# Filler matmuls in the segment-sum path of the graph hop phases

A Trainium2 kernel in raw Bass, reviewed for correctness before it was run.

## The reference

~~~python
import numpy as np
import jax
import jax.numpy as jnp
def _softmax(x, axis=-1):
    return jax.nn.softmax(x, axis=axis)
def _gelu(x):
    return jax.nn.gelu(x, approximate=True)
def _silu(x):
    return jax.nn.silu(x)
def _sigmoid(x):
    return jax.nn.sigmoid(x)
def _layernorm(x, axis=-1, eps=1e-05):
    m = jnp.mean(x, axis=axis, keepdims=True)
    v = jnp.var(x, axis=axis, keepdims=True)
    return (x - m) / jnp.sqrt(v + eps)
def _scatter_add(tgt, idx, src, axis=0):
    return tgt.at[idx].add(src)
def _segment_sum(src, seg, n):
    return jax.ops.segment_sum(src, seg, n)
kernel_name = 'mk_gnn_preln_d4_gnn_r64_cc0146'
def setup_inputs(seed: int=0):
    np.random.seed(seed)
    _w = jnp.asarray
    def _rec_inputs():
        import jax
        import jax.numpy as jnp
        _gk = jax.random.key(seed)
        x = -0.0001079 + 1 * jax.random.normal(jax.random.fold_in(_gk, 1), (100000, 64), jnp.float32)
        src = jax.random.randint(jax.random.fold_in(_gk, 2), (50000,), 0, 100000, jnp.int32)
        dst = jnp.minimum((100000 * jax.random.uniform(jax.random.fold_in(_gk, 3), (50000,)) ** 2.0).astype(jnp.int32), 99999)
        _o = jnp.argsort(dst, stable=True)
        src = src[_o]
        dst = dst[_o]
        edge_attr_32 = -8.62073e-06 + 0.999901 * jax.random.normal(jax.random.fold_in(_gk, 11), (50000, 32), jnp.float32)
        return (x, src, dst, edge_attr_32)
    x, src, dst, edge_attr_32 = _rec_inputs()
    def _L0_gnn_setup():
        import jax, jax.numpy as jnp
        import numpy as np
        NUM_NODES = 50000
        EMBED_DIM = 64
        NUM_EDGES = 1250000
        NUM_LAYERS = 3
        key = jax.random.key(seed)
        k1, k2 = jax.random.split(key)
        edge_index = jax.random.randint(k1, (2, NUM_EDGES), 0, NUM_NODES, dtype=jnp.int64) if jax.config.read('jax_enable_x64') else jax.random.randint(k1, (2, NUM_EDGES), 0, NUM_NODES, dtype=jnp.int32)
        embedding_weight = jax.random.normal(k2, (NUM_NODES, EMBED_DIM), dtype=jnp.float32)
        return {'edge_index': edge_index, 'embedding_weight': embedding_weight}
    _L0_gnn_all = _L0_gnn_setup()
    _L0_gnn_in = {k: v for k, v in _L0_gnn_all.items() if k in ()}
    del _L0_gnn_all
    def _L1_gnn_setup():
        import jax, jax.numpy as jnp
        import numpy as np
        N_NODES = 100000
        N_EDGES = 15625
        NODE_DIM = 64
        EDGE_DIM = 32
        EPS = 1e-05
        SLOPE = 0.1
        def _mlp2(v, W1, b1, W2, b2):
            h = jax.nn.leaky_relu(v @ W1 + b1, negative_slope=SLOPE)
            return h @ W2 + b2
        key = jax.random.key(seed)
        ks = jax.random.split(key, 8)
        s = 0.05
        return {'x': jax.random.normal(ks[0], (N_NODES, NODE_DIM), dtype=jnp.float32), 'edge_attr': jax.random.normal(ks[1], (N_EDGES, EDGE_DIM), dtype=jnp.float32), 'W1n': jax.random.normal(ks[2], (NODE_DIM, 2 * NODE_DIM), dtype=jnp.float32) * s, 'b1n': jnp.zeros((2 * NODE_DIM,), dtype=jnp.float32), 'W2n': jax.random.normal(ks[3], (2 * NODE_DIM, NODE_DIM), dtype=jnp.float32) * s, 'b2n': jnp.zeros((NODE_DIM,), dtype=jnp.float32), 'W1e': jax.random.normal(ks[4], (EDGE_DIM, NODE_DIM), dtype=jnp.float32) * s, 'b1e': jnp.zeros((NODE_DIM,), dtype=jnp.float32), 'W2e': jax.random.normal(ks[5], (NODE_DIM, NODE_DIM), dtype=jnp.float32) * s, 'b2e': jnp.zeros((NODE_DIM,), dtype=jnp.float32), 'res_w': jnp.ones((1,), dtype=jnp.float32), 'dp_scale': jnp.ones((1,), dtype=jnp.float32), 'gamma': jnp.ones((NODE_DIM,), dtype=jnp.float32), 'beta': jnp.zeros((NODE_DIM,), dtype=jnp.float32), 'edge_index': jax.random.randint(ks[6], (2, N_EDGES), 0, N_NODES, dtype=jnp.int64) if jax.config.jax_enable_x64 else jax.random.randint(ks[6], (2, N_EDGES), 0, N_NODES, dtype=jnp.int32)}
    _L1_gnn_all = _L1_gnn_setup()
    _L1_gnn_in = {k: v for k, v in _L1_gnn_all.items() if k in ('W1n', 'b1n', 'W2n', 'b2n', 'W1e', 'b1e', 'W2e', 'b2e', 'res_w', 'dp_scale', 'gamma', 'beta')}
    del _L1_gnn_all
    def _L2_gnn_setup():
        import jax, jax.numpy as jnp
        import numpy as np
        NUM_NODES = 100000
        EMBED_DIM = 64
        NUM_LAYERS = 3
        NUM_EDGES = 50000
        def _lightgcn_embedding(emb, edge_index):
            n = emb.shape[0]
            src, dst = (edge_index[0], edge_index[1])
            deg = jax.ops.segment_sum(jnp.ones(src.shape[0], dtype=emb.dtype), dst, num_segments=n)
            deg_inv_sqrt = jnp.where(deg > 0, jax.lax.rsqrt(jnp.maximum(deg, 1.0)), 0.0)
            w = deg_inv_sqrt[src] * deg_inv_sqrt[dst]
            x = emb
            out = emb
            for _ in range(NUM_LAYERS):
                x = jax.ops.segment_sum(w[:, None] * x[src], dst, num_segments=n)
                out = out + x
            return out / (NUM_LAYERS + 1)
        key = jax.random.key(seed)
        k_emb, k_edge = jax.random.split(key)
        emb = jax.random.normal(k_emb, (NUM_NODES, EMBED_DIM), dtype=jnp.float32) * 0.1
        edge_index = jax.random.randint(k_edge, (2, NUM_EDGES), 0, NUM_NODES, dtype=jnp.int64)
        return {'emb': emb, 'edge_index': edge_index}
    _L2_gnn_all = _L2_gnn_setup()
    _L2_gnn_in = {k: v for k, v in _L2_gnn_all.items() if k in ()}
    del _L2_gnn_all
    def _L3_gnn_setup():
        import jax, jax.numpy as jnp
        import numpy as np
        NUM_USERS = 100000
        NUM_MOVIES = 50000
        NUM_NODES = NUM_USERS + NUM_MOVIES
        EMB_DIM = 64
        N_LAYERS = 3
        N_EDGES = 62500
        key = jax.random.key(seed)
        k_e, k_w = jax.random.split(key)
        edge_index = jax.random.randint(k_e, (2, N_EDGES), 0, NUM_NODES, dtype=jnp.int64 if jax.config.jax_enable_x64 else jnp.int32)
        emb_weight = jax.random.normal(k_w, (NUM_NODES, EMB_DIM), dtype=jnp.float32)
        return {'edge_index': edge_index, 'emb_weight': emb_weight}
    _L3_gnn_all = _L3_gnn_setup()
    _L3_gnn_in = {k: v for k, v in _L3_gnn_all.items() if k in ()}
    del _L3_gnn_all
    return {'x': x, 'src': src, 'dst': dst, 'edge_attr_32': edge_attr_32, 'L1_gnn_W1n': _L1_gnn_in['W1n'], 'L1_gnn_b1n': _L1_gnn_in['b1n'], 'L1_gnn_W2n': _L1_gnn_in['W2n'], 'L1_gnn_b2n': _L1_gnn_in['b2n'], 'L1_gnn_W1e': _L1_gnn_in['W1e'], 'L1_gnn_b1e': _L1_gnn_in['b1e'], 'L1_gnn_W2e': _L1_gnn_in['W2e'], 'L1_gnn_b2e': _L1_gnn_in['b2e'], 'L1_gnn_res_w': _L1_gnn_in['res_w'], 'L1_gnn_dp_scale': _L1_gnn_in['dp_scale'], 'L1_gnn_gamma': _L1_gnn_in['gamma'], 'L1_gnn_beta': _L1_gnn_in['beta']}
def reference(x, src, dst, edge_attr_32, L1_gnn_W1n, L1_gnn_b1n, L1_gnn_W2n, L1_gnn_b2n, L1_gnn_W1e, L1_gnn_b1e, L1_gnn_W2e, L1_gnn_b2e, L1_gnn_res_w, L1_gnn_dp_scale, L1_gnn_gamma, L1_gnn_beta):
    import jax
    import jax.numpy as jnp
    def _L0_gnn_ref(edge_index, embedding_weight):
        import jax, jax.numpy as jnp
        import numpy as np
        NUM_NODES = 50000
        EMBED_DIM = 64
        NUM_EDGES = 1250000
        NUM_LAYERS = 3
        row, col = (edge_index[0], edge_index[1])
        n = embedding_weight.shape[0]
        deg = jax.ops.segment_sum(jnp.ones_like(row, dtype=embedding_weight.dtype), row, num_segments=n)
        deg_inv_sqrt = jnp.where(deg > 0, jax.lax.rsqrt(jnp.maximum(deg, 1.0)) * jnp.where(deg > 0, 1.0, 0.0) + jax.lax.rsqrt(jnp.maximum(deg, 1.0)) * 0.0, 0.0)
        deg_inv_sqrt = jnp.where(deg > 0, jax.lax.rsqrt(jnp.maximum(deg, 1.0)), 0.0)
        x = embedding_weight
        acc = x
        for _ in range(NUM_LAYERS):
            m = deg_inv_sqrt[row][:, None] * x[col]
            x = jax.ops.segment_sum(m, row, num_segments=n) * deg_inv_sqrt[:, None]
            acc = acc + x
        return acc / (NUM_LAYERS + 1)
    def _L1_gnn_ref(x, edge_attr, W1n, b1n, W2n, b2n, W1e, b1e, W2e, b2e, res_w, dp_scale, gamma, beta, edge_index):
        import jax, jax.numpy as jnp
        import numpy as np
        N_NODES = 100000
        N_EDGES = 15625
        NODE_DIM = 64
        EDGE_DIM = 32
        EPS = 1e-05
        SLOPE = 0.1
        def _mlp2(v, W1, b1, W2, b2):
            h = jax.nn.leaky_relu(v @ W1 + b1, negative_slope=SLOPE)
            return h @ W2 + b2
        num_nodes = x.shape[0]
        x_t = _mlp2(x, W1n, b1n, W2n, b2n)
        e_t = _mlp2(edge_attr, W1e, b1e, W2e, b2e)
        src, dst = (edge_index[0], edge_index[1])
        msgs = x_t[src] * e_t * dp_scale
        aggregated = jax.ops.segment_sum(msgs, dst, num_segments=num_nodes)
        out = x + aggregated * res_w
        mu = jnp.mean(out, axis=-1, keepdims=True)
        var = jnp.mean(jnp.square(out - mu), axis=-1, keepdims=True)
        return (out - mu) * jax.lax.rsqrt(var + EPS) * gamma + beta
    def _L2_gnn_ref(emb, edge_index):
        import jax, jax.numpy as jnp
        import numpy as np
        NUM_NODES = 100000
        EMBED_DIM = 64
        NUM_LAYERS = 3
        NUM_EDGES = 50000
        def _lightgcn_embedding(emb, edge_index):
            n = emb.shape[0]
            src, dst = (edge_index[0], edge_index[1])
            deg = jax.ops.segment_sum(jnp.ones(src.shape[0], dtype=emb.dtype), dst, num_segments=n)
            deg_inv_sqrt = jnp.where(deg > 0, jax.lax.rsqrt(jnp.maximum(deg, 1.0)), 0.0)
            w = deg_inv_sqrt[src] * deg_inv_sqrt[dst]
            x = emb
            out = emb
            for _ in range(NUM_LAYERS):
                x = jax.ops.segment_sum(w[:, None] * x[src], dst, num_segments=n)
                out = out + x
            return out / (NUM_LAYERS + 1)
        return _lightgcn_embedding(emb, edge_index)
    def _L3_gnn_ref(edge_index, emb_weight):
        import jax, jax.numpy as jnp
        import numpy as np
        NUM_USERS = 100000
        NUM_MOVIES = 50000
        NUM_NODES = NUM_USERS + NUM_MOVIES
        EMB_DIM = 64
        N_LAYERS = 3
        N_EDGES = 62500
        row, col = (edge_index[0], edge_index[1])
        num_nodes = emb_weight.shape[0]
        deg = jax.ops.segment_sum(jnp.ones_like(col, dtype=emb_weight.dtype), col, num_segments=num_nodes)
        deg_inv_sqrt = jnp.where(deg > 0, jax.lax.rsqrt(jnp.maximum(deg, 1.0)), 0.0)
        deg_inv_sqrt = jnp.where(deg > 0, deg ** (-0.5), 0.0)
        norm = deg_inv_sqrt[row] * deg_inv_sqrt[col]
        embs = emb_weight
        acc = emb_weight
        for _ in range(N_LAYERS):
            msgs = norm[:, None] * embs[row]
            embs = jax.ops.segment_sum(msgs, col, num_segments=num_nodes)
            acc = acc + embs
        return acc / (N_LAYERS + 1)
    edge_index = jnp.stack([src, dst])
    h = jnp.maximum(_layernorm(x, axis=-1), 0.0)
    x = x + _L0_gnn_ref(edge_index, h)
    h = jnp.maximum(_layernorm(x, axis=-1), 0.0)
    x = x + _L1_gnn_ref(h, edge_attr_32, L1_gnn_W1n, L1_gnn_b1n, L1_gnn_W2n, L1_gnn_b2n, L1_gnn_W1e, L1_gnn_b1e, L1_gnn_W2e, L1_gnn_b2e, L1_gnn_res_w, L1_gnn_dp_scale, L1_gnn_gamma, L1_gnn_beta, edge_index)
    h = jnp.maximum(_layernorm(x, axis=-1), 0.0)
    x = x + _L2_gnn_ref(h, edge_index)
    h = jnp.maximum(_layernorm(x, axis=-1), 0.0)
    x = x + _L3_gnn_ref(edge_index, h)
    return x
_drawn_inputs = setup_inputs
def setup_inputs(seed=0):
    import zlib
    import numpy as np
    out = dict(_drawn_inputs(seed))
    spreads = {'L1_gnn_b1n': (0.0, 0.8),
     'L1_gnn_b2n': (0.0, 0.659),
     'L1_gnn_b1e': (0.0, 2.0),
     'L1_gnn_b2e': (0.0, 2.0),
     'L1_gnn_gamma': (1.0, 0.2),
     'L1_gnn_beta': (0.0, 0.1)}
    factors = {'edge_attr_32': 8.0,
     'L1_gnn_W1n': 8.0,
     'L1_gnn_W2n': 5.483,
     'L1_gnn_W1e': 8.0,
     'L1_gnn_W2e': 7.024}
    for name, (base, spread) in spreads.items():
        noise = np.random.default_rng([zlib.crc32(name.encode()), seed]).standard_normal(out[name].shape)
        drawn = base * np.exp(spread * noise) if base else spread * noise
        out[name] = jnp.asarray(drawn.astype(out[name].dtype))
    for name, factor in factors.items():
        out[name] = (out[name] * factor).astype(out[name].dtype)
    return out
~~~

## The kernel before

This version passed the check below.

Parts that the change does not touch are left out, as marked.

~~~python
from contextlib import ExitStack
import concourse.bass as bass
from concourse import mybir
F32 = mybir.dt.float32
F16 = mybir.dt.float16
I32 = mybir.dt.int32
ALU = mybir.AluOpType
ACT = mybir.ActivationFunctionType
AX_X = mybir.AxisListType.X
P = 128
C = 64
CE = 32
N = 100000
E0 = 50000
T = 392
E = T * P
NC = 784
NP = NC * P
PADKEY = NP - 1
G = 7
NG = T // G
GC = G * C
NLO = 256
NHI = NP // NLO
ZROW = E
TROWS = E + P
SKIP = float(1 << 20)
EPS = 1e-5
SLOPE = 0.1
TB = 98
NTB = T // TB
DCH = 28
NDC = NC // DCH
DW = 8 + C
assert NG % 2 == 0 and NDC * DCH == NC and NTB * TB == T
class Phase:
    def __init__(self, nc, ctx):
        self.nc, self.ctx, self.sets, self.n, self.kept = nc, ctx, ([], []), -1, {}
        self.names, self.previous = {}, 0
# ... lines 40 to 43 left out
    def sem(self, name):
        if name not in self.names:
            pool, k = self.sets[self.n % 2], len(self.names)
            if k == len(pool):
                pool.append(self.ctx.enter_context(self.nc.semaphore(f"phase{self.n % 2}_{k}")))
            self.names[name] = pool[k]
        return self.names[name]
    def landed(self, name, total):
        if name not in self.kept:
            self.kept[name] = Landed(self.ctx.enter_context(self.nc.semaphore(name)))
# ... lines 54 to 57 left out
class Landed:
    def __init__(self, sem):
        self.sem, self.at, self.end = sem, 0, 0
    def next(self, total):
# ... lines 62 to 67 left out
class Chain:
    def __init__(self, eng, sem, base=0):
        self.eng, self.sem, self.base, self.n = eng, sem, base, 0
    def do(self, ins):
        ins.then_inc(self.sem, 1)
        self.n += 1
    def wait(self):
        self.eng.wait_ge(self.sem, self.base + self.n)
def turns(eng, n, body, last_apart=False):
    body(0)
    with eng.Fori(1, n - last_apart) as i:
# ... lines 79 to 87 left out
def program(nc, x, src, dst, attr_t, w1n, b1n, w2n, b2n, w1e, b1e, w2e, b2e, res_w, dp_scale, gamma, beta, out):
    with ExitStack() as ctx:
        def sb(name, shape, dt=F32):
            return ctx.enter_context(nc.sbuf_tensor(name, shape, dt))
        def psum(name, shape):
            return ctx.enter_context(nc.psum_tensor(name, shape, F32))
        def dram(name, shape):
            return nc.dram_tensor(name, shape, F32).ap()
        ph = Phase(nc, ctx)
        lowrow = [nc.dram_tensor(f"lowrow{a}", [E], F16).ap() for a in range(2)]
# ... lines 98 to 122 left out
        TS = T + 2 * G
# ... lines 124 to 131 left out
        def lend(*shape, dt=F32):
# ... lines 133 to 139 left out
            if dt != F32:
                a = a.bitcast(dt)
            if len(shape) == 2:
                a = a.rearrange("p (a b) -> p a b", a=shape[0])
            if len(shape) == 3:
                a = a.rearrange("p (a b c) -> p a b c", a=shape[0], b=shape[1])
            return a
# ... lines 147 to 152 left out
        WORK = 14600
        work = sb("work", [P, WORK])
        cursor = [0]
        def take(*shape, dt=F32, parts=P, first=0):
# ... lines 157 to 162 left out
            if dt != F32:
                a = a.bitcast(dt)
            if len(shape) == 2:
                a = a.rearrange("p (a b) -> p a b", a=shape[0])
            if len(shape) == 3:
                a = a.rearrange("p (a b c) -> p a b c", a=shape[0], b=shape[1])
            return a
        bank = [psum(f"bank{k}", [P, 512]) for k in range(8)]
        class Norm:
            def __init__(self, name, n):
                self.n = n
                self.s_var, self.s_root, self.s_shift, self.s_out = (
# ... lines 175 to 194 left out
            STEPS = 7
# ... lines 196 to 214 left out
        def keys():
# ... lines 216 to 227 left out
            with nc.Block() as block:
# ... lines 229 to 262 left out
                def _(dve):
                    dve.wait_ge(s_iota, 2)
                    nc.vector.tensor_copy(steps16[:], whole)
                    nc.vector.tensor_copy(lane_col[:], lane)
                    dve.wait_ge(s_in, 32)
# ... lines 268 to 272 left out
                    dve.wait_ge(s_const, 6)
                    nc.vector.tensor_copy(strict16[:], strict[:])
                    for a in range(2):
                        dve.wait_ge(s_turn, 2 * NTB * (a + 1))
# ... lines 277 to 289 left out
                    dve.wait_ge(s_col, 9)
                @block.tensor
                def _(pe):
                    pe.wait_ge(s_conv, 3)
                    pe.wait_ge(s_const, 6)
                    for a in range(2):
                        for j, rows in enumerate((rowf, rowl)):
                            for b in range(NTB):
                                nc.tensor.transpose(bank[2 * a + j][:, b * TB:(b + 1) * TB],
                                                    rows[:, a, b * P:(b + 1) * P], ident[0:TB, 0:TB]
                                                    ).then_inc(s_turn, 1)
        def tables():
# ... lines 302 to 314 left out
            with nc.Block() as block:
# ... lines 316 to 328 left out
                def _(dve):
                    def hot(i, b, a, n):
                        if reused(i, b, 1):
                            dve.wait_ge(s_used, n - 1)
                        for k in range(G):
                            t = bass.ds((i * 2 + b) * G + k, 1)
                            nc.vector.tensor_scalar(low_hot[a][:, k, :], steps16[:, 0:NLO], low_col[:, a, t], None,
                                                    ALU.is_equal)
                            ins = nc.vector.tensor_scalar(high_hot[a][:, k, :], steps16[:], high_col[:, a, t], None,
                                                          ALU.is_equal)
                        ins.then_inc(s_hot, 1)
# ... lines 340 to 368 left out
                    assert c.n == 20, c.n
                @block.tensor
                def _(pe):
                    def add_up(i, b, a, n):
                        pe.wait_ge(s_hot, n + 1)
                        for k in range(G):
                            for h in range(2):
                                first = not reused(i, b, 1) and k == 0
                                ins = nc.tensor.matmul(bank[2 * a + h][:, 0:NHI], low_hot[a][:, k, h * P:(h + 1) * P],
                                                       high_hot[a][:, k, :], start=first, stop=k == G - 1,
                                                       skip_group_check=True)
                        ins.then_inc(s_used, 1)
                    turns(pe, NG // 2, turn_of(add_up))
                    pe.wait_ge(s_dve, 4)
                    for a in range(2):
                        for k in range(2):
                            ins = nc.tensor.matmul(bank[4 + a][:, 0:NHI], ones[:], cnt[:, a, k * NHI:(k + 1) * NHI],
                                                   start=k == 0, stop=k == 1)
                    ins.then_inc(s_pe, 1)
                    for a in range(2):
                        nc.tensor.matmul(bank[a][:, 0:NHI], strict[:], cnt[:, a, 0:NHI], start=True, stop=True)
                        nc.tensor.matmul(bank[6 + a][:, 0:NHI], strict[:], cnt[:, a, NHI:NC], start=True, stop=False)
                        ins = nc.tensor.matmul(bank[6 + a][:, 0:NHI], ones[:], cnt[:, a, 0:NHI], start=False, stop=True)
                    ins.then_inc(s_pe, 1)
        def ranks():
# ... lines 394 to 406 left out
            XB = 4
# ... lines 408 to 412 left out
            with nc.Block() as block:
# ... lines 414 to 434 left out
                def _(act):
# ... lines 436 to 442 left out
                    for a in range(2):
                        fours(act, a, split)
                @block.tensor
                def _(pe):
                    def group(a, i, b, g):
# ... lines 448 to 451 left out
                        for k in range(G):
                            for h in range(2):
                                ins = nc.tensor.matmul(bank[2 * a + h][:, 0:NHI], low_hot[b % 2][:, k, h * P:(h + 1) * P],
                                                       high_hot[b % 2][:, k, :], start=not later_group and k == 0,
                                                       stop=k == G - 1, skip_group_check=True)
                        ins.then_inc(s_sum[a], 1)
                        for k in range(G):
# ... lines 459 to 463 left out
                            for j in range(k + 1):
                                ins = nc.tensor.matmul(x[:, 0:NHI], same[b % 2][j][:, (k - j) * P:(k - j + 1) * P],
                                                       high_hot[b % 2][:, j, :], start=j == 0,
                                                       stop=j == k and not later_group)
                            if later_group:
                                for h in range(2):
                                    w = turned[b % 2][:, h, k * P:(k + 1) * P]
                                    nc.tensor.matmul(x[:, 0:NHI], w, big[b % 2][:, h, :], start=False, stop=False)
                                    ins = nc.tensor.matmul(x[:, 0:NHI], w, rest[b % 2][:, h, :], start=False,
                                                           stop=h == 1)
                            ins.then_inc(s_x[a], 1)
# ... lines 475 to 477 left out
                def _(dve):
# ... lines 479 to 484 left out
                    def build(a, i, b, g, k):
                        t = bass.ds(g * G + k, 1)
                        nc.vector.tensor_scalar(low_hot[b % 2][:, k, :], steps16[:, 0:NLO], low_col[:, a, t], None, ALU.is_equal)
                        nc.vector.tensor_scalar(high_hot[b % 2][:, k, :], steps16[:], high_col[:, a, t], None, ALU.is_equal)
                        nc.vector.tensor_scalar(same[b % 2][k], rows16[b % 2][:, k * P:G * P], low_col[:, a, t], None, ALU.is_equal
                                                ).then_inc(s_own[a], 1)
                    def close(a, i, b, g):
# ... lines 492 to 495 left out
                        for k in range(G):
                            ins = nc.vector.tensor_tensor(same[b % 2][k][:, 0:P], same[b % 2][k][:, 0:P], strict16[:], ALU.mult)
                        ins.then_inc(s_build[a], 1)
                    def remain(a, i, b, g):
# ... lines 500 to 525 left out
                    for a in range(2):
# ... lines 527 to 530 left out
                        def turn(i):
                            for b in range(4):
                                step(a, i, b, i * 4 + b)
                        turns(dve, NG // 4, turn, True)
                        dve.wait_ge(s_pick[a], T)
        def records():
# ... lines 537 to 541 left out
            RING, EG = 7, 4
            NE = T // EG
# ... lines 544 to 558 left out
            with nc.Block() as block:
                @block.sync
                def _(sp):
# ... lines 562 to 570 left out
                    rounds(sp, load)
                @block.tensor
                def _(pe):
                    pe.wait_ge(s_w, 64)
                    def products(i, b, g):
                        c = b % 2
                        pe.wait_ge(s_at[c], i * (16 * RING) + (b // 2 * 16 + 16))
                        if reused(i, b, 2):
                            pe.wait_ge(s_zb, g - 1)
                        nc.tensor.matmul(bank[c][0:C, 0:EG * P], w1, at[c], start=True, stop=True).then_inc(s_z, 1)
                        pe.wait_ge(s_hid, g + 1)
                        if reused(i, b, 2):
                            pe.wait_ge(s_ft, g - 1)
                        for k in range(EG):
                            o = bank[2 + c][:, k * C:(k + 1) * C]
                            nc.tensor.matmul(o, hid[c][:, k * P:(k + 1) * P], w2, start=True, stop=False)
                            mm = nc.tensor.matmul(o, ones_row[:], b2, start=False, stop=True)
                        mm.then_inc(s_mm, 1)
                    rounds(pe, products)
# ... lines 590 to 662 left out
        def columns():
# ... lines 664 to 672 left out
            with nc.Block() as block:
                @block.sync
                def _(sp):
# ... lines 676 to 684 left out
                    for a in range(2):
                        v = skey[a].rearrange("(t e) -> t e", e=P)
                        for b in range(NTB):
                            lo = 1 if b == 0 else 0
                            sp.dma_start(ends[lo:TB, a, b:b + 1], v[b * TB + lo - 1:(b + 1) * TB - 1, P - 1:P],
                                         allow_slow_non_contiguous=True).then_inc(s_ft, 16)
                    sp.wait_ge(s_same, 2)
                    for a in range(2):
                        sp.dma_start(joins[a].rearrange("(b p e) -> p b e", b=NTB, p=TB),
                                     same[:, a, :].rearrange("p (b e) -> p b e", b=NTB)).then_inc(s_put, 16)
                    sp.wait_ge(s_put, 64)
                @block.tensor
                def _(pe):
                    pe.wait_ge(s_dve, 2)
                    for a in range(2):
                        for b in range(NTB):
                            nc.tensor.transpose(bank[4 * a + b][0:TB, 0:P], skey_col[:, a, b * TB:(b + 1) * TB],
                                                ident[:]).then_inc(s_turn, 1)
                @block.vector
                def _(dve):
                    c = Chain(dve, s_dve)
                    dve.wait_ge(s_in, 32)
                    for a in range(2):
                        c.do(nc.vector.tensor_copy(skey_col[:, a, :], meta[a][:, :, 0]))
                    nc.vector.memset(ends, -1.0).then_inc(s_z, 1)
                    for a in range(2):
                        c.do(nc.vector.reciprocal(rdeg[:, a, :], meta[a][:, :, 1]))
                        c.do(nc.vector.tensor_copy((hop1_idx, src_idx)[a][:, 0:T], meta[a][:, :, 2]))
                        c.do(nc.vector.tensor_copy(end_idx[:, a, 0:T], meta[a][:, :, 3]))
                        c.do(nc.vector.tensor_copy(scat_idx[:, a, 0:T], meta[a][:, :, 4]))
                        for t in (end_idx[:, a, :], scat_idx[:, a, :], (hop1_idx, src_idx)[a][:, :]):
                            c.do(nc.vector.memset(t[:, T:TS], 0))
                    c.do(nc.vector.tensor_copy(dst_idx[:, 0:T], meta[1][:, :, 0]))
                    c.do(nc.vector.memset(dst_idx[:, T:TS], 0))
                    for a in range(2):
                        for b in range(NTB):
                            dve.wait_ge(s_turn, a * NTB + b + 1)
                            nc.vector.tensor_copy(rows[:, a, b * P:(b + 1) * P], bank[4 * a + b][0:TB, 0:P]
                                                  ).then_inc(s_rows, 1)
                    dve.wait_ge(s_ft, 16 * 2 * NTB)
                    for a in range(2):
                        nc.vector.tensor_tensor(
                            *(t[:, a, :].rearrange("p (b e) -> p b e", b=NTB) for t in (same, rows)),
                            bcast(ends[:, a, :], P), ALU.is_equal).then_inc(s_same, 1)
                    c.wait()
        def select(a, g, kr, sel, s_sel):
            nc.vector.tensor_tensor(sel, kr, bcast(skey_col[:, a, bass.ds(g * G, G)], P), ALU.is_equal
                                    ).then_inc(s_sel, 1)
        def load_keys(sp, a, g, keys_all, sem):
            sp.dma_start(keys_all.rearrange("p k e -> p (k e)"),
                         skey[a].unsqueeze(0)[:, bass.ds(g * (G * P), G * P)].to_broadcast([P, G * P])
                         ).then_inc(sem, 16)
        class Sums:
            TOP = P - 32
            def __init__(self, name, a, pairs):
                self.a, self.pairs = a, pairs
                self.s_tile, self.s_in, self.s_zero = (ph.sem(f"{name}_{what}") for what in ("tile", "handed", "zero"))
                self.s_join = [ph.sem(f"{name}_join{b}") for b in range(2)]
                self.inn = [take(C, parts=P, first=self.TOP) for _ in range(2)]
                start = cursor[0]
                self.join = [take(G, P, parts=P, first=self.TOP) for _ in range(2)]
                self.join_row = [work[P - 1:P, start + b * G * P:start + (b + 1) * G * P] for b in range(2)]
            def start(self, dve):
                for t in self.join:
                    nc.vector.memset(t, 0.0).then_inc(self.s_zero, 1)
            def load(self, sp, i, b, g):
                if reused(i, b, 2):
                    sp.wait_ge(*self.summed(g - 1))
                elif b == 0:
                    sp.wait_ge(self.s_zero, 2)
                sp.dma_start(self.join_row[b % 2], joins[self.a].unsqueeze(0)[:, bass.ds(g * (G * P), G * P)]
                             ).then_inc(self.s_join[b % 2], 16)
            def out(self, b, k):
                two = self.pairs[b % len(self.pairs)]
                return bank[two[k % 2]][:, (k // 2) * C:(k // 2 + 1) * C]
            def halves(self, b, g, *arrays):
                for c in range(2):
                    n = (G + 1 - c) // 2
                    ps = bank[self.pairs[b % len(self.pairs)][c]][:, 0:n * C].rearrange("p (k d) -> p k d", k=n)
                    yield (ps, *arrays_of(arrays, g, c, n))
            def add_up(self, pe, i, b, g, sel, rows):
                pe.wait_ge(self.s_join[b % 2], i * (TURN // 2 * 16) + (b // 2 * 16 + 16))
                for k in range(G):
                    t, o = g * G + k, self.out(b, k)
                    before = reused(i, b, 1) or k > 0
                    if before and k == 0 and len(self.pairs) == 1:
                        wait_apart(pe, ph.sem("passed_pe"), (self.s_in, t))
                    ins = nc.tensor.matmul(o, sel[:, k, :], rows[:, k, :], start=True, stop=not before)
                    if before:
                        pe.wait_ge(self.s_in, t)
                        ins = nc.tensor.matmul(o, self.join[b % 2][:, k, :], self.inn[(b + k + 1) % 2], start=False,
                                               stop=True)
                    ins.then_inc(self.s_tile, 1)
            def hand_on(self, act, i, b, g, k):
                if reused(i, b, 1) or k:
                    act.wait_ge(self.s_tile, g * G + k)
                    o = self.out(b, k - 1) if k else self.out(b - 1, G - 1)
                    nc.scalar.activation(self.inn[(b + k + 1) % 2], o[self.TOP:P, :], ACT.Copy).then_inc(self.s_in, 1)
            def summed(self, n):
                return self.s_in, n * G
        def arrays_of(arrays, g, c, n):
            for t in arrays:
                if g is None:
                    yield t[:, c:G:2, ...]
                else:
                    yield t[:, bass.ds(g * G + c, n, 2), ...]
        NB = 4
        TURN = 8
        NT = NG // TURN
        DH = DCH // 2
        assert NT * TURN == NG and NDC == 4 * NT and DH == 2 * G
        def hop(a, source, idx, norm=False, fresh=False, to_table=None, to_nodes=None, dense=None):
            ph.next()
            s_kr = [ph.sem(f"h_kr{b}") for b in range(2)]
            got_in = [ph.landed(f"got{b}", 16 * G * (NG // NB)) for b in range(NB)]
            s_st = [ph.sem(f"h_st{b}") for b in range(2)]
            put_out = [ph.landed(f"put{b}", 16 * G * (NG // 2) if to_nodes is not None else 0) for b in range(2)]
            s_dve, s_stage, s_sel, s_tab, s_acc, s_scat, s_sidx = (
                ph.sem(n) for n in ("h_dve", "h_stage", "h_sel", "h_tab", "h_acc", "h_scat", "h_sidx"))
            s_nin, s_nfree, s_ndone, s_nout, s_ndve = (
                [ph.sem(f"{n}{f}") for f in range(2)] for n in ("n_in", "n_free", "n_done", "n_stored", "n_dve"))
            cursor[0] = 0
            got = [take(G, C) for _ in range(NB)]
            gidx = [take(G, dt=I32) for _ in range(NB)]
            kr = [take(G, P) for _ in range(2)]
            sel = [take(G, P) for _ in range(2)]
            tb = [take(G, C) for _ in range(2)]
            sidx = [take(G, dt=I32) for _ in range(2)]
            sums = Sums("h", a, [(2 * b, 2 * b + 1) for b in range(NB)])
            ln = Norm("h", G) if norm else None
            if dense is not None:
                cur, h, res = ([take(DH, C) for _ in range(2)] for _ in range(3))
                nln = [Norm(f"nl{f}", DH) for f in range(2)]
                gb, bb = (t[:].unsqueeze(1).to_broadcast([P, DH, C]) for t in (gamma_b, beta_b))
                v1, vo = ([t[:, :, f * DH:(f + 1) * DH, :] for f in range(2)] for t in node_chunks()[2:])
            def groups(eng, body):
                def turn(i):
                    for b in range(TURN):
                        body(i, b, i * TURN + b)
                turns(eng, NT, turn, norm)
            def ahead(i, b):
                return not isinstance(i, int) or i < NT - 1 or b < TURN - 1
            def uses(i, b, n):
                return i * (TURN // n) + b // n
            with nc.Block() as block:
                @block.sync
                def _(sp):
                    ph.clear_previous(sp)
                    def load(i, b, g):
                        if reused(i, b, 2):
                            sp.wait_ge(s_sel, g - 1)
                        load_keys(sp, a, g, kr[b % 2], s_kr[b % 2])
                        sums.load(sp, i, b, g)
                        f = b % 2
                        if dense is not None and b < 2:
                            if later(i):
                                sp.wait_ge(s_nfree[f], i)
                            sp.dma_start(cur[f], v1[f][i + dense * NT]).then_inc(s_nin[f], 16)
                        if dense is not None and 2 <= b < 4 and later(i):
                            sp.wait_ge(s_ndone[f], i)
                            sp.dma_start(vo[f][i + (dense * NT - 1)], res[f]).then_inc(s_nout[f], 16)
                    groups(sp, load)
                    if dense is not None:
                        for f in range(2):
                            sp.wait_ge(s_ndone[f], NT)
                            sp.dma_start(vo[f][dense * NT + NT - 1], res[f]).then_inc(s_nout[f], 16)
                        for f in range(2):
                            sp.wait_ge(s_nout[f], 16 * NT)
                @block.scalar
                def _(act):
                    if to_table is not None:
                        view = to_table[0:E, :].rearrange("(g k p) d -> g p k d", k=G, p=P)
                    def store(i, b, g):
                        if to_table is not None:
# ... lines 859 to 864 left out
                    def group(i, b, g):
                        for k in range(G):
                            sums.hand_on(act, i, b, g, k)
                            if norm and ahead(i, b):
                                if k == 0:
                                    ln.root(act, g + 1)
                                rows = got[(b + 1) % NB]
                                ln.apply(act, rows, rows, ACT.Relu, g + 1, range(k, k + 1))
                            if dense is not None and (b or later(i)):
# ... lines 874 to 881 left out
                    groups(act, group)
                    sums.hand_on(act, NT, 0, NG, 0)
                    if dense is not None:
                        apply_stage(NT, -1, range(DH))
# ... lines 886 to 890 left out
                def _(pool):
                    passed = ph.sem("passed_pool")
                    def scatter(g, b):
                        wait_apart(pool, passed, (s_scat, g + 1))
                        for k in range(G):
                            nc.gpsimd.indirect_dma_start(
                                to_nodes, bass.IndirectOffsetOnAxis(ap=sidx[b][:, k:k + 1], axis=0),
                                tb[b][:, k, :], None, bounds_check=NP - 1, oob_is_err=False
                            ).then_inc(put_out[b].sem, 16)
                    def gather(i, b, g):
                        wait_apart(pool, passed, (s_stage, g + 1),
                                   *([sums.summed(g - (NB - 1))] if reused(i, b, NB) else []))
                        for k in range(G):
                            nc.gpsimd.indirect_dma_start(
                                got[b % NB][:, k, :], None, source,
                                bass.IndirectOffsetOnAxis(ap=gidx[b % NB][:, k:k + 1], axis=0)
                            ).then_inc(got_in[b % NB].sem, 16)
                        if to_nodes is not None and reused(i, b, 2):
                            scatter(g - 2, b % 2)
                    groups(pool, gather)
                    if to_nodes is not None:
                        for b in range(2):
                            scatter(NG - 2 + b, b)
                        for b in range(2):
                            pool.wait_ge(put_out[b].sem, put_out[b].end)
                @block.tensor
                def _(pe):
                    def sum_group(i, b, g):
                        pe.wait_ge(s_sel, g + 1)
                        if reused(i, b, NB):
                            pe.wait_ge(s_acc, g * 2 - 2 * (NB - 1))
                        if norm:
                            ln.done(pe, g)
                        else:
                            pe.wait_ge(got_in[b % NB].sem, uses(i, b, NB) * (16 * G) + (got_in[b % NB].at + 16 * G))
                        sums.add_up(pe, i, b, g, sel[b % 2], got[b % NB])
                    groups(pe, sum_group)
                @block.vector
                def _(dve):
                    def stage(g, b):
                        nc.vector.tensor_scalar(gidx[b % NB], idx[:, bass.ds(g * G, G)], 1.0, None, ALU.mult
                                                ).then_inc(s_stage, 1)
                    def post(i, b, g):
                        b2, cols = b % 2, bass.ds(g * G, G)
                        dve.wait_ge(*sums.summed(g + 1))
                        if to_table is not None:
                            if reused(i, b, 2):
                                dve.wait_ge(s_st[b2], uses(i, b, 2) * 16)
                            for c, (ps, rd) in enumerate(sums.halves(b, g, rdeg[:, a, :])):
                                nc.vector.tensor_tensor(tb[b2][:, c:G:2, :], ps, bcast(rd, C), ALU.mult
                                                        ).then_inc(s_tab, 1)
                        for ps, ac in sums.halves(b, g, acc):
                            if fresh:
                                nc.vector.tensor_scalar(ac, ps, 1.0, None, ALU.mult).then_inc(s_acc, 1)
# ... lines 945 to 984 left out
                    def rows_in(i, b):
                        dve.wait_ge(got_in[b % NB].sem, uses(i, b, NB) * (16 * G) + (got_in[b % NB].at + 16 * G))
                    def statistics(i, b, g):
                        rows_in(i, b)
                        stage(g + 2, b + 2)
                        ln.stats(Chain(dve, s_dve, g * Norm.STEPS), got[b % NB], g)
                        ln.shift(dve, g)
                    def turn(i):
                        nd = [Chain(dve, s_ndve[f], i * (4 + 4 * Norm.STEPS)) for f in range(2)]
                        for b in range(TURN):
                            g = i * TURN + b
                            dve.wait_ge(s_kr[b % 2], uses(i, b, 2) * 16 + 16)
                            if reused(i, b, 2):
                                dve.wait_ge(*sums.summed(g - 1))
                            select(a, g, kr[b % 2], sel[b % 2], s_sel)
                            if dense is not None and (b or later(i)):
# ... lines 1001 to 1012 left out
                        if dense is not None:
                            assert all(c.n == 4 + 4 * Norm.STEPS for c in nd)
                    sums.start(dve)
                    stage(0, 0)
                    stage(1, 1)
# ... lines 1018 to 1089 left out
        def mlp_layer():
# ... lines 1091 to 1114 left out
            sel = [room(TURN + 4 + k, P) for k in range(4)]
            sums = Sums("m", 1, [(5, 6)])
            ln_in, ln_out = Norm("mi", 2 * G), Norm("mo", G)
            xt = bank[4]
# ... lines 1119 to 1130 left out
            with nc.Block() as block:
                @block.sync
                def _(sp):
# ... lines 1134 to 1138 left out
                    def load(i, b, g):
                        if reused(i, b, 2):
                            sp.wait_ge(s_sel, g - 1)
                        load_keys(sp, 1, g, kr[b % 2], s_kr[b % 2])
                        sums.load(sp, i, b, g)
                        if reused(i, b, 2):
                            sp.wait_ge(s_msg, g - 1)
# ... lines 1146 to 1151 left out
                def _(pool):
# ... lines 1153 to 1164 left out
                    turns(pool, NT, turn)
                @block.tensor
                def _(pe):
                    pe.wait_ge(s_w, 64)
                    def first(i, b, g):
                        wait_apart(pe, ph.sem("passed_pe"), (s_h, g + 1), *([(s_ht, g)] if reused(i, b, 1) else []))
                        for k in range(G):
                            half = bank[k // 4][0:C, (k % 4) * P:(k % 4 + 1) * P]
                            mm = nc.tensor.transpose(half, h[b % 4][:, k, :], ident[:])
                        mm.then_inc(s_turn, 1)
                        pe.wait_ge(s_ht, g + 1)
                        if reused(i, b, 1):
                            pe.wait_ge(s_zb, g)
                        for r in range(2):
                            mm = nc.tensor.matmul(bank[2 + r][:, 0:GC], w1, ht[:, r, :], start=True, stop=True)
                        mm.then_inc(s_z, 1)
                    def second(i, b, g):
# ... lines 1182 to 1184 left out
                        for k in range(G):
                            mm = nc.tensor.matmul(xt[:, k * C:(k + 1) * C], hid[:, k * P:(k + 1) * P], w2,
                                                  start=True, stop=True)
                        mm.then_inc(s_xt, 1)
                    def add_up(i, b, g):
                        pe.wait_ge(s_msg, g + 1)
                        if reused(i, b, 1):
                            pe.wait_ge(s_o, g * 2)
                        sums.add_up(pe, i, b, g, sel[b % 4], msg[b % 2])
                    def slot(i, b, g):
                        if age(i, b, 1):
# ... lines 1196 to 1202 left out
                def _(act):
# ... lines 1204 to 1222 left out
                    def slot(i, b, g):
                        if age(i, b, 0):
                            first(i, b, g)
                        for k in range(G):
                            if age(i, b, 1) and k:
                                sums.hand_on(act, i, b - 1, g - 1, k)
                            if k == 2 and age(i, b, 2):
                                ln_out.root(act, g - 2)
                            if k == G - 1 and age(i, b, 1):
                                sums.hand_on(act, i, b - 1, g - 1, G)
                            if k >= 3 and age(i, b, 2):
                                ln_out.apply(act, o[b % 2], o[b % 2], ACT.Identity, g - 2,
# ... lines 1235 to 1242 left out
                def _(dve):
# ... lines 1244 to 1249 left out
                    def first(i, b, g):
                        dve.wait_ge(s_kr[b % 2], i * (16 * TURN // 2) + (b // 2 * 16 + 16))
                        if reused(i, b, 4):
                            dve.wait_ge(*sums.summed(g - 3))
                        select(1, g, kr[b % 2], sel[b % 4], s_sel)
                        dve.wait_ge(got_in[b].sem, i * (32 * G) + (got_in[b].at + 32 * G))
# ... lines 1256 to 1270 left out
                    def third(i, b, g):
                        if reused(i, b, 2):
                            dve.wait_ge(s_st[b % 2], i * (16 * TURN // 2) + b // 2 * 16)
                        dve.wait_ge(*sums.summed(g + 1))
                        for ps, to, own in sums.halves(b, None, o[b % 2], h[b % 4][:, G:2 * G, :]):
                            nc.vector.scalar_tensor_tensor(to, ps, res_col[:], own, ALU.mult, ALU.add).then_inc(s_o, 1)
                        dve.wait_ge(s_o, g * 2 + 2)
# ... lines 1278 to 1287 left out
                    def slot(i, b, g):
# ... lines 1289 to 1300 left out
                        if age(i, b, 2):
                            ln_out.shift(dve, g - 2)
                    sums.start(dve)
                    dve.wait_ge(s_w, 64)
                    stage(0, 0)
# ... lines 1306 to 1308 left out
        DG = 2 * G
        ND = T // DG
        def between(update, final):
# ... lines 1312 to 1333 left out
            with nc.Block() as block:
# ... lines 1335 to 1403 left out
                if final:
                    @block.gpsimd
                    def _(pool):
                        def scatter(i, b, g):
                            wait_apart(pool, ph.sem("passed_pool"), (s_done, g + 1))
                            for k in range(DG):
                                nc.gpsimd.indirect_dma_start(
                                    out, bass.IndirectOffsetOnAxis(ap=sidx[b][:, k:k + 1], axis=0),
                                    cur[b][:, k, :], None, bounds_check=NP - 1, oob_is_err=False).then_inc(s_st[b], 16)
                        groups(pool, scatter)
                        for b in range(4):
# ... lines 1415 to 1419 left out
        columns()
        hop(0, x, hop1_idx, norm=True, fresh=True, to_table=table[0])
        hop(0, table[0], end_idx[:, 0, :], to_table=table[1])
        hop(0, table[1], end_idx[:, 0, :], to_nodes=z0)
# ... lines 1424 to 1431 left out
def kernel(x, src, dst, edge_attr_32, L1_gnn_W1n, L1_gnn_b1n, L1_gnn_W2n, L1_gnn_b2n, L1_gnn_W1e, L1_gnn_b1e,
# ... lines 1433 to 1450 left out
    args = [nc.dram_tensor(n, a.shape, mybir.dt.from_np(a.dtype), kind="ExternalInput").ap() for n, a in arrays.items()]
    args.append(nc.dram_tensor("nodes_out", (NP, C), F32, kind="ExternalOutput").ap())
# ... lines 1453 to 1456 left out
~~~

## The change

The hop phases spend much of their time with the tensor engine waiting for the carry that the scalar engine hands from one tile to the next, so the array's clock gate can fall back to half rate. The change adds a `filler` option to `Sums` and turns it on for the hops. After each tile's sum the tensor engine then runs one extra 256-column fp16 matmul of constants already in SBUF, written to the unused upper half of a PSUM bank that the hop already owns. Nothing reads the result, and the numbers computed by the kernel are meant to stay the same.

~~~diff
--- before.py
+++ after.py
@@ -735,10 +735,10 @@
                          skey[a].unsqueeze(0)[:, bass.ds(g * (G * P), G * P)].to_broadcast([P, G * P])
                          ).then_inc(sem, 16)
         class Sums:
             TOP = P - 32
-            def __init__(self, name, a, pairs):
-                self.a, self.pairs = a, pairs
+            def __init__(self, name, a, pairs, filler=False):
+                self.a, self.pairs, self.filler = a, pairs, filler
                 self.s_tile, self.s_in, self.s_zero = (ph.sem(f"{name}_{what}") for what in ("tile", "handed", "zero"))
                 self.s_join = [ph.sem(f"{name}_join{b}") for b in range(2)]
                 self.inn = [take(C, parts=P, first=self.TOP) for _ in range(2)]
                 start = cursor[0]
@@ -774,8 +774,12 @@
                         pe.wait_ge(self.s_in, t)
                         ins = nc.tensor.matmul(o, self.join[b % 2][:, k, :], self.inn[(b + k + 1) % 2], start=False,
                                                stop=True)
                     ins.then_inc(self.s_tile, 1)
+                    if self.filler:
+                        two = self.pairs[b % len(self.pairs)]
+                        nc.tensor.matmul(bank[two[k % 2]][:, 256:512], strict16[:], steps16[:, 0:256], start=True,
+                                         stop=True, skip_group_check=True)
             def hand_on(self, act, i, b, g, k):
                 if reused(i, b, 1) or k:
                     act.wait_ge(self.s_tile, g * G + k)
                     o = self.out(b, k - 1) if k else self.out(b - 1, G - 1)
@@ -809,9 +813,9 @@
             kr = [take(G, P) for _ in range(2)]
             sel = [take(G, P) for _ in range(2)]
             tb = [take(G, C) for _ in range(2)]
             sidx = [take(G, dt=I32) for _ in range(2)]
-            sums = Sums("h", a, [(2 * b, 2 * b + 1) for b in range(NB)])
+            sums = Sums("h", a, [(2 * b, 2 * b + 1) for b in range(NB)], filler=True)
             ln = Norm("h", G) if norm else None
             if dense is not None:
                 cur, h, res = ([take(DH, C) for _ in range(2)] for _ in range(3))
                 nln = [Norm(f"nl{f}", DH) for f in range(2)]
~~~

## The check

The check is the build for the chip, then a run in the instruction-level simulator with its race detector on. The run must end, and the outputs must be finite and agree with the reference within bounds. The ways it can end:

A. it passes
B. a data race: two accesses to the same memory (SBUF, PSUM or DRAM) that nothing orders, a PSUM bank conflict among them
C. a semaphore race: a wait that different increments can meet, or an increment or clear that is not ordered with a wait and can change what the wait sees
D. deadlock or hang: instructions wait on each other for ever, whether the build finds the cycle, the simulator stops, or the run times out
E. NaN or inf turns up in an output or on the way
F. wrong values: finite, but they differ from the reference by more than the check allows
G. a read of memory that was never written or still holds another tile's data, or an access out of bounds
H. the build refuses the kernel: no space, an operand or instruction that the hardware rules do not allow, or a check of the builder such as low-precision accumulation
I. the chip stops the program with an error

## The review, before the run

**PSUM banks: tensor engine against scalar engine.** This place deserves the least trust.

In a hop the pairs are `[(2 * b, 2 * b + 1) for b in range(NB)]`, so tile k of a group lies in `bank[two[k % 2]]`, columns `(k // 2) * C` onward. Before the change, PE signalled tile t with `ins.then_inc(self.s_tile, 1)`. Its next write was the `sel` product of tile t+1 in the other bank of the pair, or in the next pair after k = 6. PE came back to the first bank only at tile t+2, after the join matmul of t+1 had waited for `pe.wait_ge(self.s_in, t)`. Alternating the banks kept PE out of the bank that ACT was reading.

The filler is issued after that increment and writes `bank[two[k % 2]][:, 256:512]`, the bank just signalled. Take group 0, tile 0:
- PE finishes `sel` into bank 0, columns 0:64, and s_tile becomes 1.
- PE issues the filler into bank 0, columns 256:512, on all 128 partitions.
- ACT, in `hand_on` with k = 1, passes `act.wait_ge(self.s_tile, g * G + k)`, which is s_tile >= 1. It reads `o[self.TOP:P, :]`, which is bank 0, partitions 96 to 127.

The increment belongs to the matmul before the filler, so s_tile >= 1 says nothing about the filler. PE does not wait for s_in until the join matmul of tile 1, which comes after the filler. Neither engine is ordered against the other.

The columns are disjoint, but the bank and the quadrant 96–127 are shared. The Trainium skill's PSUM page says that a TensorE write and a ScalarE read in one bank and quadrant collide even at disjoint columns. It also says that the hardware does not arbitrate. The pattern repeats at all 392 tiles of every hop.

**PSUM banks: tensor engine against vector engine.** `post` waits for `sums.summed(g + 1)`, so s_in >= (g+1)·7. ACT grants that after s_tile of tile 6. The filler after tile 6 goes to the pair's even bank, which `halves` with c = 0 reads on DVE. It is unordered there too. The filler after tile 5, in the odd bank, is covered: it precedes tile 6 in PE order, and PE matmuls complete in order.

**Accumulation.** Safe. The filler's `start=True` clears the written-bits of its whole bank. It runs only between complete tiles, after the join with `stop=True`, and the next tile in that bank begins with its own `start=True`. Bits are cleared, not data, so earlier tile sums survive.

**Columns and shapes.** Safe. Tiles use at most (6 // 2 + 1)·64 = 256 columns, so 256:512 is free. The output is 256 fp32, within one bank. `strict16` is used as P×P, and `steps16[:, 0:NLO]` elsewhere shows 256 columns exist.

**Operands.** Both constants are written in `keys()`, an earlier block. Their use as `steps16[:]` and `strict16[:]` looks like allocated tensors rather than lent views. Their declarations are not shown, so a later overwrite is a small residual risk.

**Semaphores and progress.** The filler waits for nothing and increments nothing. The totals of s_tile, s_in and s_acc are unchanged, so it adds neither a deadlock nor a semaphore race.

**Bank reuse four groups later.** PE order places the old filler before the new group, and `s_acc` still orders DVE's reads before the new writes.

**MLP layer.** `Sums("m", 1, [(5, 6)])` keeps `filler=False` and is unaffected.

**Numerics.** The filler's values are finite and never read.

**Could it still pass?** Only if the detector compares bytes and ignores banks. The bank alternation, and the extra s_in wait for the single-pair case, suggest that the design respects banks. A filler in the other bank, `two[(k + 1) % 2]`, would have avoided ACT's current read.

Chances: A 9%, B 84%, C 1%, D 1%, E 1%, F 1%, G 1%, H 1%, I 1%.
Forecast: B.

## The result

The version failed with a data race.

~~~text
PsumBankConflict: PSUM bank conflict (core 0): Activation READ(bank0) and the earlier PE WRITE(bank0) both use PSUM bank 0, partitions 96-127, and nothing orders them: the earlier instruction is PE instruction #10270 and engine Activation is only synchronized with PE instructions through #10269. Two engines may not access one 2048-byte PSUM bank within the same 32-partition quadrant at the same time, reads included and whether or not their bytes overlap (here partitions 0-127 on PE and 96-127 on Activation): the bank is one single-ported RAM per partition and the hardware does not arbitrate. On trn2 the NEFF runs to completion and NRT reports TRAINIUM_NC_ERROR_TYPE_PSUM_COLLISION (NRT_EXEC_COMPLETED_WITH_ERR, code 1004), a colliding read can return corrupted data and a colliding Activation or DVE write is mostly dropped; measured for every pairing of a PE write, an Activation read or write and a DVE read or write in one block, clean across quadrants and across banks. Order the two with a semaphore wait, or put them on different banks. (neuron-cc's scheduler fences such pairs, in a pass concourse does not run; Tile serializes the accesses to each PSUM bank.)
Prior Instruction I-11733 :  PE Matmult out=[dt.float32@bank0_set+256:[[512, 128], [1, 256]]] in=[dt.float16@steps16_set:[[392, 128], [1, 256]], dt.float16@strict16_set:[[128, 128], [1, 128]]] start_tensor_calc=True stop_tensor_calc=True tile_size=(128, 128) tile_position=(0, 0) 
Current Instruction I-10306 : ACT Activation wait:S[phase1_21]>=1 out=[dt.float32@work_set+1407914:[[14600, 32], [1, 64]]] in=[dt.float32@bank0_set+49152:[[512, 32], [1, 64]], 0, 1, 0] func=ActivationFunctionType.Copy  update:S[phase1_22]++1
~~~

## The repair

A later version passed the same check. Against the failing version:

~~~diff
--- before.py
+++ after.py
@@ -763,28 +763,28 @@
                     ps = bank[self.pairs[b % len(self.pairs)][c]][:, 0:n * C].rearrange("p (k d) -> p k d", k=n)
                     yield (ps, *arrays_of(arrays, g, c, n))
             def add_up(self, pe, i, b, g, sel, rows):
                 pe.wait_ge(self.s_join[b % 2], i * (TURN // 2 * 16) + (b // 2 * 16 + 16))
                 for k in range(G):
                     t, o = g * G + k, self.out(b, k)
                     before = reused(i, b, 1) or k > 0
                     if before and k == 0 and len(self.pairs) == 1:
                         wait_apart(pe, ph.sem("passed_pe"), (self.s_in, t))
+                    if self.filler:
+                        two = self.pairs[b % len(self.pairs)]
+                        nc.tensor.matmul(bank[two[k % 2]][:, 256:512], strict16[:], steps16[:, 0:256], start=True,
+                                         stop=True, skip_group_check=True)
                     ins = nc.tensor.matmul(o, sel[:, k, :], rows[:, k, :], start=True, stop=not before)
                     if before:
                         pe.wait_ge(self.s_in, t)
                         ins = nc.tensor.matmul(o, self.join[b % 2][:, k, :], self.inn[(b + k + 1) % 2], start=False,
                                                stop=True)
                     ins.then_inc(self.s_tile, 1)
-                    if self.filler:
-                        two = self.pairs[b % len(self.pairs)]
-                        nc.tensor.matmul(bank[two[k % 2]][:, 256:512], strict16[:], steps16[:, 0:256], start=True,
-                                         stop=True, skip_group_check=True)
             def hand_on(self, act, i, b, g, k):
                 if reused(i, b, 1) or k:
                     act.wait_ge(self.s_tile, g * G + k)
                     o = self.out(b, k - 1) if k else self.out(b - 1, G - 1)
                     nc.scalar.activation(self.inn[(b + k + 1) % 2], o[self.TOP:P, :], ACT.Copy).then_inc(self.s_in, 1)
             def summed(self, n):
                 return self.s_in, n * G
         def arrays_of(arrays, g, c, n):
             for t in arrays:
~~~

## Which parts matter

Each of these was run through the same check:

- only the part of the repair at lines 772 to 772 (from `ins = nc.tensor.matmul(o, sel[:, k, :], rows[:, k, :], start=True, sto`) of the failing version: failed with a data race, as before
- only the part of the repair at lines 778 to 781 (from `if self.filler:`) of the failing version: passed the check

## Why

**The fault.** It is the position of the added lines in `add_up`. They come after `ins.then_inc(self.s_tile, 1)`, and they write `bank[two[k % 2]][:, 256:512]`, the bank that holds the tile just signalled.

The tool's message can be counted out. The Activation instruction waits for a semaphore to reach 1. In `hand_on` the wait is `act.wait_ge(self.s_tile, g * G + k)`, and with G = 7 the value 1 means g = 0, k = 1. Its source is `bank0_set+49152`. A row is 512 elements, so 49152 is partition 96, column 0: tile 0's sum, read through `o[self.TOP:P, :]`. The earlier PE instruction writes `bank0_set+256` with 256 columns on 128 partitions, from `strict16` and `steps16`. That is the filler after tile 0.

The order of events is this:
1. For tile 0 `before` is false, so the `sel` product is the instruction that carries the increment. It raises `s_tile` to 1.
2. PE issues the filler into bank 0. It waits for nothing and signals nothing.
3. ACT passes its wait on `s_tile` and reads bank 0, partitions 96–127.

Nothing orders steps 2 and 3. The message says the same: ACT is synchronised with PE through #10269, and the filler is #10270. PE's next wait on ACT is `pe.wait_ge(self.s_in, t)` for tile 1, which comes after the filler. The columns are disjoint, but the rule goes by bank and 32-partition quadrant.

By the code, the same gap stands after every tile. After k = 6 it also faces the vector engine, which reads the even bank through `halves`. The tool stopped at the first conflict, so no run shows these others.

**The repair.** It deletes the lines after the increment and puts the same matmul before the `sel` product. The runs of parts separate the two halves:
- Adding the early filler while keeping the late one still failed with a data race.
- Deleting the late filler alone passed.

So the deletion removes the fault. On its own it also leaves no filler at all, because nothing then uses `self.filler`. The inserted lines cure nothing; they restore the extra matmul at a place that the full repair's pass shows to be accepted.

That place is ordered by existing code. The filler of tile t now precedes the matmul that raises `s_tile` to t + 1, and PE completes matmuls in order. ACT's read of tile t, and DVE's later read of the group, therefore come after it.

Looking backwards, inside a group the filler of tile t enters the bank of tile t − 2. The join of tile t − 1 has already waited for `s_in` >= t − 1, which ACT grants only after reading tile t − 2. ACT may still be reading tile t − 1, but that lies in another bank. Before a pair is used again, `pe.wait_ge(s_acc, g * 2 - 2 * (NB - 1))` holds PE until DVE has finished group g − 4.

This is a cure by real ordering, not a silenced check. The constructor's `filler` argument and `filler=True` in `hop` switch the added lines on; the repair keeps both unchanged.

**Not settled.** No run shows what speed the filler gains.

## On a chip

It would do harm on a chip where the two accesses overlap: ACT's copy of the carry could return corrupted data, which `join` then adds into later tiles, and the run can end with status 1004 (near the edge of the overlap the PSUM page reports wrong data even without the error). This rests on the tool message and on the Trainium skill's PSUM page, which measured PE writes against ScalarE reads in one bank and quadrant, disjoint columns included; how often the two overlap in this kernel was not run.

## The review in hindsight

The forecast was right, and so were the cause and the first instance: tile 0, bank 0, partitions 96–127, with `hand_on` at k = 1. The deciding step was "the increment belongs to the matmul before the filler, so s_tile >= 1 says nothing about the filler". The review then applied the bank-and-quadrant rule although columns 256:512 are disjoint from the tile's.

One suggestion stops short. The review says that `two[(k + 1) % 2]` "would have avoided ACT's current read". That holds for ACT, because the join of tile t has already waited for the read of tile t − 1. After k = 6, however, that filler would land in the odd bank, which DVE reads with c = 1 in `halves`, and nothing would order the two. The review had worked out this DVE gap for the even bank, so the same argument shows that the other bank is no repair (not run). The shorter way was to move the filler ahead of the tile's `sel` product, as the repair does; between that product and the join, its `start=True` would clear the open sum's written-bits.

## What to carry to other kernels

When an instruction is added after the one that carries a semaphore increment, the wait on that increment does not cover it. List every engine that the increment releases, and compare PSUM banks and 32-partition quadrants rather than columns. A write whose result nobody reads still occupies its bank. Placed before the signalling matmul on the same engine, it is covered by the increment that already exists; the earlier readers of that bank, and any accumulation group open in it whose written-bits a `start=True` would clear, must then be checked as well.
